# A change to a kernel

A Trainium2 kernel in Tile for eight cores. Each change is traced through the code before it is run; then its result is given, and at the end why.

## The inputs

From the reference program:

~~~python
kernel_name = 'mk_xattn_ffn_d1_seqx_r4_f7578e'
~~~

The reference program's inputs, by name, type and shape, before any split over the cores:

~~~text
x: bfloat16 [4, 512, 512]
ctx_2048: bfloat16 [4, 512, 512]
L0_ffn_Wg: bfloat16 [512, 4]
L0_ffn_bg: bfloat16 [4]
L0_ffn_W1: bfloat16 [4, 512, 2048]
L0_ffn_W2: bfloat16 [4, 2048, 512]
~~~

## The kernel

This version passes the check below.

~~~python
import contextlib
import concourse.bass as bass
import concourse.tile as tile
from concourse import mybir
from concourse.libnrt import PhysicalAddress, get_dma_mask_from_physical, logical_to_physical_core_id
F32 = mybir.dt.float32
F16 = mybir.dt.float16
BF = mybir.dt.bfloat16
ALU = mybir.AluOpType
ACT = mybir.ActivationFunctionType
AX = mybir.AxisListType
GROUPS = [list(range(8))]
def input_shard_spec():
    rows = (("core_a", "core_b"), "hbm", None)
    return {
        "x": rows,
        "ctx_2048": rows,
        "L0_ffn_W1": (("core_a", "core_b"), None, None),
        "L0_ffn_W2": (("core_a", "core_b"), None, None),
    }
N_ENG = 8
def root_of(arm):
    first = arm.logical - arm.logical % 8
    phys = logical_to_physical_core_id(first, arm.node_id_4)
    pa = PhysicalAddress.from_phys(phys)
    mask, left = 0, get_dma_mask_from_physical(arm.pa.phys, phys)
    for e in reversed(range(16)):
        if (left >> e) & 1 and mask.bit_count() < N_ENG:
            mask |= 1 << e
    return pa, mask
def kernel(tc, ins, outs):
    nc = tc.nc
    x, ctx = ins["x"], ins["ctx_2048"]
    wg, bg, w1, w2 = ins["L0_ffn_Wg"], ins["L0_ffn_bg"], ins["L0_ffn_W1"], ins["L0_ffn_W2"]
    out = outs[0]
    V, S, G, T = nc.vector, nc.scalar, nc.gpsimd, nc.tensor
    pid = V.partition_id()
    pid_all = nc.partition_id()
    with tc.sbuf_pool(name="const", bufs=1) as cp, \
         tc.sbuf_pool(name="work", bufs=2) as wp, \
         tc.psum_pool(name="pb", bufs=3) as pb, \
         tc.psum_pool(name="ps", bufs=2) as ps:
        ET = mybir.EngineType
        rall = cp.tile([32, 8, 128], BF, name="rall")
        xall = cp.tile([128, 8, 2, 512], BF, name="xall")
        slall = cp.tile([128, 8, 32], BF, name="slall")
        call = cp.tile([128, 8, 4], BF, name="call")
        exchange = contextlib.ExitStack()
        cc = exchange.enter_context(tc.collective(replica_groups=GROUPS, shared_outs=[rall[:], xall[:], slall[:], call[:]], sems=6))
        def tokens(sem, t, c0, c1):
            dst = xall[:, :, t, c0:c1]
            return dst, cc.sems[sem], cc.remote_dma_broadcast_einops(dst, xn[:, t, c0:c1], remote_sem=cc.sems[sem], repeat="R p f -> S p R f")
        with tc.manual_schedule(engines={ET.PE, ET.Activation, ET.DVE, ET.Pool}):
            xt = [cp.tile([128, 512], BF, name=f"xt{t}") for t in range(2)]
            xw = [cp.tile([128, 4, 132], BF, name=f"xw{t}") for t in range(2)]
            ct = [cp.tile([128, 512], BF, name=f"ct{t}") for t in range(2)]
            for t in range(2):
                nc.sync.dma_start(out=xt[t][:], in_=x[0, 128 * t:128 * t + 128, :])
                nc.sync.dma_start(out=ct[t][:], in_=ctx[0, 128 * t:128 * t + 128, :])
            wgb = cp.tile([128, 4, 4], BF, name="wgb")
            nc.sync.dma_start(out=wgb[:], in_=wg.rearrange("(k p) e -> p k e", p=128))
            bgb = cp.tile([128, 4], BF, name="bgb")
            nc.sync.dma_start(out=bgb[:], in_=bg[None, :].broadcast_to([128, 4]))
            w1s = cp.tile([128, 4, 2048], BF, name="w1s")
            w2s = cp.tile([128, 16, 512], BF, name="w2s")
            for k in range(4):
                nc.sync.dma_start(out=w1s[:, k, :], in_=w1[0, 128 * k:128 * (k + 1), :])
            for k in range(4):
                nc.sync.dma_start(
                    out=w2s[:, 4 * k:4 * k + 4, :],
                    in_=w2[0, 512 * k:512 * (k + 1), :].rearrange("(k p) d -> p k d", p=128))
            S.preload_act_table_set("natural_log_exp_and_others")
            zero = cp.tile([128, 512], BF, name="zero")
            V.memset(zero[:], 0.0)
            eps = cp.tile([128, 1], F32, name="eps")
            V.memset(eps[:], 1e-5)
            mhalf = cp.tile([128, 1], F32, name="mhalf")
            V.memset(mhalf[:], -0.5)
            tiny = cp.tile([128, 1], F32, name="tiny")
            V.memset(tiny[:], 1e-30)
            bd64 = cp.tile([128, 128], BF, name="bd64")
            V.memset(bd64[:], 0.0)
            for g in range(2):
                V.memset(bd64[64 * g:64 * g + 64, 64 * g:64 * g + 64], 1.0)
            lb = cp.tile([128, 1], F32, name="lb")
            V.memset(lb[:], 0.34657359027997264 * 30)
            l5 = cp.tile([128, 1], F32, name="l5")
            V.memset(l5[:], 0.34657359027997264 * 30 + 1.6094379124341003)
            c64 = cp.tile([128, 128], BF, name="c64")
            V.memset(c64[:], 1.0 / 64)
            for t in range(2):
                G.memset(xw[t][:, :, 128:132], 0.0)
            oneb = cp.tile([128, 128], BF, name="oneb")
            V.memset(oneb[:], 1.0)
            diff = cp.tile([128, 128], F32, name="diff")
            G.iota(diff[:], pattern=[[1, 128]], base=0, channel_multiplier=-1, allow_small_or_imprecise_dtypes=True)
            idb = cp.tile([128, 128], BF, name="idb")
            G.tensor_scalar(out=idb[:], in0=diff[:], scalar1=0.0, scalar2=None, op0=ALU.is_equal)
            vT = cp.tile([128, 4, 4, 65], BF, name="vT")
            G.memset(vT[:, :, :, 64:65], 1.0)
            tri = cp.tile([128, 128], BF, name="tri")
            G.tensor_scalar(out=tri[:], in0=diff[:], scalar1=0.5, scalar2=None, op0=ALU.is_gt)
            idw = cp.tile([128, 4, 132], F32, name="idw")
            G.tensor_scalar(out=idw[:, :, 0:128], in0=diff[:].unsqueeze(1).broadcast_to([128, 4, 128]), scalar1=0.0,
                            scalar2=None, op0=ALU.is_equal)
            iota = cp.tile([128, 512], BF, name="iota")
            G.iota(iota[:], pattern=[[1, 512]], base=-256, channel_multiplier=0, allow_small_or_imprecise_dtypes=True)
            iotap = cp.tile([128, 4], F32, name="iotap")
            G.iota(iotap[:], pattern=[[128, 4]], base=-256, channel_multiplier=1, allow_small_or_imprecise_dtypes=True)
            h3 = cp.tile([128, 2, 4, 4], BF, name="h3")
            ntri = cp.tile([128, 4, 4], F32, name="ntri")
            sel4 = cp.tile([32, 2, 4], F32, name="sel4")
            selb = cp.tile([32, 2, 4], F32, name="selb")
            iotan = cp.tile([128, 128], BF, name="iotan")
            ntri_b = cp.tile([128, 128], BF, name="ntri_b")
            halfb = cp.tile([128, 1], BF, name="halfb")
            iotas = cp.tile([128, 128], F32, name="iotas")
            noneb = cp.tile([128, 128], BF, name="noneb")
            cid64 = cp.tile([128, 1], F32, name="cid64")
            dm2 = cp.tile([128, 65], F16, name="dm2")
            dmn = cp.tile([128, 65], F16, name="dmn")
            stp = cp.tile([128, 65], F32, name="stp")
            iotah = cp.tile([128, 256], F16, name="iotah")
            hb32 = cp.tile([128, 32], BF, name="hb32")
            base = cp.tile([128, 16], F32, name="base")
            def pool_consts():
                G.memset(h3[:], 0.0)
                for i in range(2):
                    G.memset(hb2[:, i:i + 1], 128.0 - 256.0 * i)
                G.memset(row0[:], 0.0)
                G.memset(row0[0:1, :], 1.0)
                for i, v in enumerate((65536.0, 512.0, 8.0)):
                    G.memset(k3[:, i, :], v)
                for t in range(2):
                    G.memset(zs[t][:, 0, :], 0.0)
                G.memset(ntri[:], 0.0)
                for i in range(1, 4):
                    G.memset(ntri[:, i, 0:i], -1e-30)
                G.iota(sel4[:], pattern=[[-16, 2], [-4, 4]], base=0, channel_multiplier=1, allow_small_or_imprecise_dtypes=True)
                G.tensor_scalar(out=selb[:], in0=sel4[:], scalar1=-0.5, scalar2=None, op0=ALU.is_gt)
                G.tensor_scalar(out=sel4[:], in0=sel4[:], scalar1=3.5, scalar2=None, op0=ALU.is_lt)
                G.tensor_tensor(out=selb[:], in0=selb[:], in1=sel4[:], op=ALU.mult)
                for g in range(2):
                    G.iota(cid64[64 * g:64 * g + 64, :], pattern=[[0, 1]], base=0, channel_multiplier=1, allow_small_or_imprecise_dtypes=True)
                G.memset(stp[:], 2.0 ** -13)
                G.memset(hb32[:], 0.0)
                G.memset(base[:], 128.0)
                G.memset(base[:, 15:16], 256.0)
                G.memset(dmn[:, 64:65], 0.0)
                G.tensor_tensor(out=dmn[:, 0:64], in0=idb[:, 0:64], in1=idb[:, 64:128], op=ALU.add)
                G.tensor_scalar(out=dm2[:], in0=dmn[:], scalar1=2.0, scalar2=None, op0=ALU.mult)
                G.tensor_scalar(out=dmn[:], in0=dmn[:], scalar1=-1.0, scalar2=None, op0=ALU.mult)
                G.tensor_scalar(out=ntri_b[:], in0=tri[:], scalar1=-1.0, scalar2=None, op0=ALU.mult)
                G.memset(noneb[:], -1.0)
                G.memset(halfb[:], 0.5)
                G.tensor_scalar(out=iotas[:], in0=iota[:, 256:384], scalar1=1.0 / 128, scalar2=-(2.0 ** -21), op0=ALU.mult, op1=ALU.add)
                G.tensor_scalar(out=iotan[:], in0=iota[:, 256:384], scalar1=1.0 / 128, scalar2=None, op0=ALU.mult)
            def tile_of(shape, dt, name):
                return cp.tile(shape, dt, name=name)
            kn = [tile_of([128, 512], BF, f"kn{t}") for t in range(2)]
            qn = [tile_of([128, 512], BF, f"qn{t}") for t in range(2)]
            xT = tile_of([128, 4, 256], BF, "xT")
            st1 = [tile_of([128, 6], F32, f"st1{t}") for t in range(2)]
            mv1 = [tile_of([128, 2], F32, f"mv1{t}") for t in range(2)]
            rs1 = [tile_of([128, 1], F32, f"rs1{t}") for t in range(2)]
            sqk = [tile_of([128, 512], BF, f"sqk{t}") for t in range(2)]
            sqq = [tile_of([128, 512], BF, f"sqq{t}") for t in range(2)]
            q0 = [tile_of([128, 512], F32, f"q0{t}") for t in range(2)]
            lns = [tile_of([128, 512], F32, f"ln{i}") for i in range(4)]
            rk = [tile_of([128, 512], F32, f"rk{t}") for t in range(2)]
            rq = [tile_of([128, 512], F32, f"rq{t}") for t in range(2)]
            negm = tile_of([128, 2, 4, 2], BF, "negm")
            att = [tile_of([128, 2, 128], F32, f"att{u}") for u in range(4)]
            x1 = tile_of([128, 2, 512], F32, "x1")
            xn = tile_of([128, 2, 512], BF, "xn")
            lg = tile_of([128, 2, 4], F32, "lg")
            st2 = tile_of([128, 2, 2, 6], F32, "st2")
            mv2 = tile_of([128, 2, 2], F32, "mv2")
            rs2 = tile_of([128, 2], F32, "rs2")
            mk = tile_of([128, 2], BF, "mk")
            lpx = tile_of([128, 2, 4], F32, "lpx")
            lga = tile_of([128, 2, 4], F32, "lga")
            lgp = tile_of([128, 4, 4], F32, "lgp")
            zs = [tile_of([128, 4, 4], F32, f"zs{t}") for t in range(2)]
            k3 = tile_of([128, 3, 4], F32, "k3")
            bd4 = tile_of([128, 4, 4], F32, "bd4")
            hbase = tile_of([128, 1], F32, "hbase")
            hb2 = tile_of([128, 2], F32, "hb2")
            row0 = tile_of([128, 128], BF, "row0")
            sel = tile_of([32, 2], BF, "sel")
            wgc = idw[:, :, 128:132]
            wg3 = tile_of([128, 4, 3, 4], BF, "wg3")
            wgr = tile_of([128, 4, 4], F32, "wgr")
            cm = tile_of([128, 2, 4, 128], BF, "cm")
            wbar = tile_of([128, 1, 4], F32, "wbar")
            bgf = tile_of([128, 4], F32, "bgf")
            pay = tile_of([32, 128], BF, "pay")
            cpay = tile_of([128, 4], BF, "cpay")
            lom0 = tile_of([128, 1], F32, "lom0")
            pbf = tile_of([128, 4, 2], BF, "pbf")
            prow = tile_of([128, 4, 256], BF, "prow")
            srow = tile_of([128, 4, 256], BF, "srow")
            comb = tile_of([128, 8, 256], BF, "comb")
            def warm(tile, n, on):
                m = on.shape[-1]
                for _ in range(n):
                    T.matmul(tile[0:m, 0, :], lhsT=on, rhs=zero[0:on.shape[0], :], start=True, stop=True)
            def pse(shape, name, dt=F32):
                return ps.tile(shape, dt, name=name, tag="sm")
            def big(shape, name):
                return pb.tile(shape, F32, name=name, tag="big")
            def bn(t):
                V.bn_stats(out=st1[t][:], in_=xt[t][:])
                V.bn_aggr(out=mv1[t][:], in_=st1[t][:])
            def rstd(t):
                if t == 0:
                    S.activation(out=rs1[t][:], in_=mv1[t][:, 1:2], func=ACT.Ln, bias=eps[:])
                    S.activation(out=rs1[t][:], in_=rs1[t][:], func=ACT.Exp, scale=-0.5)
                    return
                G.tensor_scalar(out=rs1[t][:], in0=mv1[t][:, 1:2], scalar1=1e-5, scalar2=None, op0=ALU.add)
                G.tensor_tensor(out=rs1[t][:], in0=rs1[t][:], in1=mhalf[:], op=ALU.pow)
            ALL, H0, H1 = slice(0, 512), slice(0, 256), slice(256, 512)
            def sums(sq, ss, c=ALL):
                T.matmul(ss[:, c], lhsT=bd64[:], rhs=sq[:, c], start=True, stop=True)
            def ln_of(i, ss, c=ALL):
                S.activation(out=lns[i][:, c], in_=ss[:, c], func=ACT.Ln, scale=float(2.0 ** 30), bias=tiny[:])
            def exp_of(i, dst, bias, c=ALL):
                S.activation(out=dst[:, c], in_=lns[i][:, c], func=ACT.Exp, scale=-0.5, bias=bias[:])
            def center(E, t, c=ALL):
                E.tensor_scalar(out=q0[t][:, c], in0=xt[t][:, c], scalar1=mv1[t][:, 0:1], scalar2=rs1[t][:], op0=ALU.subtract, op1=ALU.mult)
            def qsq(t, c):
                V.tensor_tensor(out=sqq[t][:, c], in0=q0[t][:, c], in1=q0[t][:, c], op=ALU.mult)
            def pool_fin(dst, r, src, floor):
                G.tensor_scalar(out=r, in0=r, scalar1=floor, scalar2=None, op0=ALU.min)
                G.tensor_tensor(out=dst, in0=r, in1=src, op=ALU.mult)
            def kfin(E, t):
                if E is G:
                    return pool_fin(kn[t][:], rk[t][:], ct[t][:], 1e12)
                E.scalar_tensor_tensor(out=kn[t][:], in0=rk[t][:], scalar=1e12, in1=ct[t][:], op0=ALU.min, op1=ALU.mult)
            def qfin(E, t, c=ALL):
                if E is G:
                    return pool_fin(qn[t][:, c], rq[t][:, c], q0[t][:, c], 5e12)
                E.scalar_tensor_tensor(out=qn[t][:, c], in0=rq[t][:, c], scalar=5e12, in1=q0[t][:, c], op0=ALU.min, op1=ALU.mult)
            def trans(src, name):
                tp = pse([128, 4, 128], name, BF)
                for k in range(4):
                    T.transpose(tp[:, k, :], src[:, 128 * k:128 * k + 128], idb[:])
                return tp
            def trans_x():
                tp = pb.tile([128, 4, 256], BF, name="tpx", tag="big")
                for t in range(2):
                    for k in range(4):
                        T.transpose(tp[:, k, 128 * t:128 * t + 128], xt[t][:, 128 * k:128 * k + 128], idb[:])
                return tp
            def v_evac(t, tp):
                V.tensor_copy(out=vT[:, :, 2 * t:2 * t + 2, 0:64], in_=tp[:].rearrange("p k (h d) -> p k h d", h=2))
            def scores(u, i, n=0):
                t, qj = u // 2, 2 * (u % 2) + i
                sp = big([128, 2, 512], "sp")
                warm(sp, n, zero[:, 0:128])
                for h in range(2):
                    hs = slice(64 * h, 64 * h + 64)
                    T.matmul(sp[:, h, :], lhsT=qn[t][hs, 128 * qj:128 * qj + 128], rhs=kn[t][hs, :], start=True, stop=True)
                return sp
            def smax(u, i, sp):
                t, qj = u // 2, 2 * (u % 2) + i
                V.tensor_reduce(out=negm[:, t, qj, :], in_=sp[:], axis=AX.X, op=ALU.max, negate=True)
            def maxrow(u, E):
                t, qh = u // 2, u % 2
                mp = pse([128, 256], "mp")
                for h in range(2):
                    hs = slice(64 * h, 64 * h + 64)
                    for j in range(2):
                        T.matmul(mp[hs, 128 * j:128 * j + 128], lhsT=negm[:, t, 2 * qh + j, h:h + 1].broadcast_to([128, 64]),
                                 rhs=idb[:], start=True, stop=True)
                mt = wp.tile([128, 256], BF, name="mt")
                if E is S:
                    S.copy(out=mt[:], in_=mp[:])
                else:
                    V.tensor_copy(out=mt[:], in_=mp[:])
                return mt
            def wtile(n=0):
                sp = big([128, 2, 2, 256], "st")
                wfill(sp, n)
                return sp
            def wfill(sp, n):
                warm(sp[:].rearrange("p h k q -> p h (k q)"), n, zero[:, 0:128])
            def weights(u, kp, mt, sp=None):
                t, qh = u // 2, u % 2
                sp = sp or wtile()
                for k in range(2):
                    kk = 128 * (2 * kp + k)
                    for h in range(2):
                        hs = slice(64 * h, 64 * h + 64)
                        T.matmul(sp[:, h, k, :], lhsT=kn[t][hs, kk:kk + 128], rhs=qn[t][hs, 256 * qh:256 * qh + 256],
                                 start=True, stop=False)
                    for h in range(2):
                        hs = slice(64 * h, 64 * h + 64)
                        T.matmul(sp[:, h, k, :], lhsT=c64[hs, :], rhs=mt[hs, :], start=False, stop=True)
                return sp
            def expo(sp):
                sm = wp.tile([128, 2, 2, 256], BF, name="smT", bufs=4)
                S.activation(out=sm[:], in_=sp[:], func=ACT.Exp)
                return sm
            def values(u, half, sm, ov):
                t = u // 2
                for n in range(8):
                    h, j, k = n // 4, n // 2 % 2, n % 2
                    T.matmul(ov[:, j, h, :], lhsT=sm[:, h, k, 128 * j:128 * j + 128],
                             rhs=vT[:, 2 * half + k, 2 * t + h, :], start=(half == 0 and n == 0), stop=(half == 1 and n == 7))
            def atts(u, ov):
                rd = wp.tile([128, 2, 2, 1], F32, name="rd")
                V.reciprocal(out=rd[:], in_=ov[:, :, :, 64:65])
                V.tensor_tensor(out=att[u][:].rearrange("p j (h d) -> p j h d", h=2), in0=ov[:, :, :, 0:64],
                                in1=rd[:].broadcast_to([128, 2, 2, 64]), op=ALU.mult)
            def rows(u, xp=None):
                t, qh = u // 2, u % 2
                xp = pse([128, 2, 132], "xp")[:] if xp is None else xp
                T.matmul(xp, lhsT=idb[:], rhs=xw[t][:, 2 * qh:2 * qh + 2, :], start=True, stop=False)
                for j in range(2):
                    T.matmul(xp[:, j, :], lhsT=att[u][:, j, :], rhs=idw[:, 2 * qh + j, :], start=False, stop=(j == 1))
                return xp
            def bn2(u, xp):
                V.bn_stats(out=st2[:, u // 2, u % 2, :], in_=xp[:, :, 0:128])
            def lsum(u, xp):
                V.tensor_reduce(out=lgp[:, u, :], in_=xp[:, :, 128:132].rearrange("p j e -> p e j"), axis=AX.X, op=ALU.add)
            def lpre(t):
                V.tensor_tensor(out=lga[:, t, :], in0=lgp[:, 2 * t, :], in1=lpx[:, t, :], op=ALU.add)
            def lpost(t):
                V.tensor_tensor(out=lga[:, t, :], in0=lgp[:, 2 * t + 1, :], in1=lga[:, t, :], op=ALU.add)
            def x1c(u, xp):
                t, qh = u // 2, u % 2
                S.copy(out=x1[:, t, 256 * qh:256 * qh + 256].rearrange("p (j c) -> p j c", j=2), in_=xp[:, :, 0:128])
            def rstd2(t):
                V.bn_aggr(out=mv2[:, t, :], in_=st2[:, t, :, :])
                S.activation(out=rs2[:, t:t + 1], in_=mv2[:, t, 1:2], func=ACT.Ln, bias=eps[:])
                S.activation(out=rs2[:, t:t + 1], in_=rs2[:, t:t + 1], func=ACT.Exp, scale=-0.5)
            def logits_x(lq):
                for t in range(2):
                    for j in range(4):
                        T.matmul(lq[:, t, 0:12], lhsT=xT[:, j, 128 * t:128 * t + 128],
                                 rhs=wg3[:, j].rearrange("p k e -> p (k e)"), start=(j == 0), stop=(j == 3))
                V.tensor_reduce(out=lpx[:], in_=lq[:, :, 0:12].rearrange("p t (k e) -> p t e k", k=3), axis=AX.X, op=ALU.add)
            def gate(t):
                lgt = lg[:, t, :]
                nmx = wp.tile([128, 1], F32, name="nmx")
                em = wp.tile([128, 4], F32, name="em")
                c1 = wp.tile([128, 4, 4], F32, name="c1")
                rk_ = wp.tile([128, 4], F32, name="rk_")
                sm = wp.tile([128, 1], F32, name="sm")
                t3 = wp.tile([128, 3, 4], F32, name="t3")
                z = zs[t]
                d4 = wp.tile([128, 4, 4], F32, name="d4")
                def pre():
                    lgt_ = lga[:, t, :]
                    V.tensor_tensor(out=d4[:], in0=lgt_.unsqueeze(1).broadcast_to([128, 4, 4]),
                                    in1=lgt_.unsqueeze(2).broadcast_to([128, 4, 4]), op=ALU.subtract)
                ops = [
                    lambda: V.scalar_tensor_tensor(out=lgt, in0=lga[:, t, :], scalar=rs2[:, t:t + 1], in1=bgf[:], op0=ALU.mult, op1=ALU.add),
                    lambda: V.scalar_tensor_tensor(out=c1[:], in0=d4[:], scalar=rs2[:, t:t + 1], in1=bd4[:], op0=ALU.mult, op1=ALU.add),
                    lambda: V.tensor_reduce(out=nmx[:], in_=lgt, axis=AX.X, op=ALU.max, negate=True),
                    lambda: V.tensor_tensor(out=c1[:], in0=c1[:], in1=ntri[:], op=ALU.is_gt),
                    lambda: V.tensor_reduce(out=rk_[:], in_=c1[:], axis=AX.X, op=ALU.add),
                ]
                def expg():
                    S.activation(out=em[:], in_=lgt, func=ACT.Exp, bias=nmx[:])
                ops2 = [
                    lambda: V.scalar_tensor_tensor(out=em[:], in0=rk_[:], scalar=1.5, in1=em[:], op0=ALU.is_lt, op1=ALU.mult, accum_out=sm[:]),
                    lambda: V.reciprocal(out=sm[:], in_=sm[:]),
                    lambda: V.scalar_tensor_tensor(out=t3[:], in0=em[:].unsqueeze(1).broadcast_to([128, 3, 4]), scalar=sm[:], in1=k3[:],
                                                   op0=ALU.mult, op1=ALU.add),
                    lambda: V.tensor_tensor(out=z[:, 1:4, :], in0=t3[:], in1=k3[:], op=ALU.subtract),
                    lambda: V.tensor_tensor(out=h3[:, t, :, 0:3].rearrange("p e k -> p k e"), in0=z[:, 1:4, :], in1=z[:, 0:3, :], op=ALU.subtract),
                ]
                return pre, ops, expg, ops2
            def mix(a, b):
                for i in range(max(len(a), len(b))):
                    for o in (a, b):
                        if i < len(o):
                            o[i]()
            def cmask(t, e):
                if t == 0:
                    return S.activation(out=cm[:, t, e, :], in_=iotas[:], func=ACT.Sign, scale=-1.0, bias=zs[t][:, 3, e:e + 1])
                V.tensor_scalar(out=cm[:, t, e, :], in0=iotan[:], scalar1=zs[t][:, 3, e:e + 1], scalar2=None, op0=ALU.is_le)
            def normed(t):
                G.tensor_scalar(out=xn[:, t, :], in0=x1[:, t, :], scalar1=mv2[:, t, 0:1], scalar2=rs2[:, t:t + 1],
                                op0=ALU.subtract, op1=ALU.mult)
            jk = big([128, 2, 512], "jk")
            V.memset(lom0[:], -(2.0 ** -7) - 2.0 ** -21)
            warm(jk, 7, zero[:, 0:128])
            S.activation(out=sqk[0][:], in_=ct[0][:], func=ACT.Square)
            bn(0)
            rstd(0)
            S.activation(out=sqk[1][:], in_=ct[1][:], func=ACT.Square)
            V.bn_stats(out=st1[1][:], in_=xt[1][:])
            center(V, 0, H0)
            V.bn_aggr(out=mv1[1][:], in_=st1[1][:])
            rstd(1)
            center(G, 1)
            qsq(0, H0)
            center(V, 0, H1)
            qsq(0, H1)
            ss = pse([128, 512], "ssk0")
            sums(sqk[0], ss)
            ln_of(0, ss)
            exp_of(0, rk[0], lb)
            warm(jk, 2, zero[:, 0:128])
            sqa = pse([128, 512], "sqa")
            sums(sqq[0], sqa, H0)
            for k in range(4):
                T.matmul(jk[:, 1, 0:4], lhsT=oneb[:], rhs=wgb[:, k, :], start=(k == 0), stop=(k == 3))
            ln_of(1, sqa, H0)
            exp_of(1, rq[0], l5, H0)
            kfin(V, 0)
            warm(jk, 2, zero[:, 0:128])
            sqb = pse([128, 512], "sqb")
            sums(sqq[0], sqb, H1)
            ln_of(1, sqb, H1)
            exp_of(1, rq[0], l5, H1)
            ssk = pse([128, 512], "ssk1")
            sums(sqk[1], ssk)
            warm(jk, 3, zero[:, 0:128])
            qfin(V, 0, H0)
            V.tensor_scalar(out=wbar[:, 0, :], in0=jk[:, 1, 0:4], scalar1=1.0 / 512, scalar2=None, op0=ALU.mult)
            V.tensor_tensor(out=wgc, in0=wgb[:], in1=wbar[:].broadcast_to([128, 4, 4]), op=ALU.subtract)
            V.tensor_copy(out=bgf[:], in_=bgb[:])
            ln_of(2, ssk)
            S.activation(out=sqq[1][:], in_=q0[1][:], func=ACT.Square)
            exp_of(2, rk[1], lb)
            sa = scores(0, 0)
            smax(0, 0, sa)
            sb = scores(0, 1)
            qfin(G, 0, H1)
            smax(0, 1, sb)
            ss = pse([128, 512], "ssq1")
            sums(sqq[1], ss)
            ln_of(3, ss)
            sa = scores(1, 0)
            kfin(G, 1)
            smax(1, 0, sa)
            tp = trans(ct[0], "tpc0")
            w00 = wtile()
            wfill(w00, 1)
            exp_of(3, rq[1], l5)
            mt = maxrow(0, S)
            S.copy(out=vT[:, :, 0:2, 0:64], in_=tp[:].rearrange("p k (h d) -> p k h d", h=2))
            sb = scores(1, 1)
            weights(0, 0, mt, w00)
            e00 = expo(w00)
            qfin(V, 1, H0)
            qfin(G, 1, H1)
            for t in range(2):
                G.tensor_copy(out=xw[t][:, :, 0:128], in_=xt[t][:].rearrange("p (k c) -> p k c", k=4))
            smax(1, 1, sb)
            w01 = weights(0, 1, mt)
            e01 = expo(w01)
            sa = scores(2, 0)
            smax(2, 0, sa)
            tp = trans(ct[1], "tpc1")
            mt1 = maxrow(1, S)
            S.copy(out=vT[:, :, 2:4, 0:64], in_=tp[:].rearrange("p k (h d) -> p k h d", h=2))
            sb = scores(2, 1)
            w10 = weights(1, 0, mt1)
            e10 = expo(w10)
            smax(2, 1, sb)
            ov0 = pse([128, 2, 2, 65], "ov")
            values(0, 0, e00, ov0)
            values(0, 1, e01, ov0)
            atts(0, ov0)
            sa = scores(3, 0)
            smax(3, 0, sa)
            G.tensor_copy(out=wg3[:, :, 0, :], in_=wgc)
            G.tensor_tensor(out=wgr[:], in0=wgc, in1=wg3[:, :, 0, :], op=ALU.subtract)
            G.tensor_copy(out=wg3[:, :, 1, :], in_=wgr[:])
            G.tensor_tensor(out=wg3[:, :, 2, :], in0=wgr[:], in1=wg3[:, :, 1, :], op=ALU.subtract)
            pool_consts()
            G.tensor_tensor(out=bd4[:], in0=bgf[:].unsqueeze(1).broadcast_to([128, 4, 4]), in1=bgf[:].unsqueeze(2).broadcast_to([128, 4, 4]),
                            op=ALU.subtract)
            mt2 = maxrow(2, S)
            w11 = weights(1, 1, mt1)
            e11 = expo(w11)
            sb = scores(3, 1)
            smax(3, 1, sb)
            xp0 = rows(0)
            x1c(0, xp0)
            bn2(0, xp0)
            lsum(0, xp0)
            w20 = weights(2, 0, mt2)
            e20 = expo(w20)
            w21 = weights(2, 1, mt2)
            e21 = expo(w21)
            mt3 = maxrow(3, V)
            ov1 = pse([128, 2, 2, 65], "ov")
            values(1, 0, e10, ov1)
            values(1, 1, e11, ov1)
            atts(1, ov1)
            V.tensor_copy(out=sel[:], in_=selb[:, :, bass.ds(pid // 2, 1)].rearrange("p t o -> p (t o)"))
            V.tensor_copy(out=hbase[:], in_=hb2[:, bass.ds(pid % 2, 1)])
            G.tensor_scalar(out=iotah[:], in0=iota[:, 256:512], scalar1=hbase[:], scalar2=1000.0, op0=ALU.subtract, op1=ALU.subtract)
            G.tensor_scalar(out=hb32[:, 0:16], in0=hbase[:].broadcast_to([128, 16]), scalar1=1.0 / 128, scalar2=None, op0=ALU.mult)
            w30 = weights(3, 0, mt3)
            e30 = expo(w30)
            w31 = weights(3, 1, mt3)
            e31 = expo(w31)
            ov2_ = pse([128, 2, 2, 65], "ov")
            values(2, 0, e20, ov2_)
            values(2, 1, e21, ov2_)
            atts(2, ov2_)
            tp = trans_x()
            V.tensor_copy(out=xT[:], in_=tp[:])
            xpt = big([128, 2, 512], "xpt")
            ov3 = pse([128, 2, 2, 65], "ov")
            xp1 = rows(1, xpt[:, 0, 0:264].rearrange("p (j c) -> p j c", j=2))
            values(3, 0, e30, ov3)
            bn2(1, xp1)
            lsum(1, xp1)
            rstd2(0)
            values(3, 1, e31, ov3)
            atts(3, ov3)
            xpu = big([128, 2, 512], "xpu")
            xp2 = rows(2, xpu[:, 0, 0:264].rearrange("p (j c) -> p j c", j=2))
            jk2 = big([128, 2, 512], "jk2")
            logits_x(jk2)
            x1c(1, xp1)
            bn2(2, xp2)
            lsum(2, xp2)
            pre0, g0, expg0, h0 = gate(0)
            pre1, g1, expg1, h1 = gate(1)
            lpre(0)
            lpre(1)
            xp3 = rows(3)
            warm(jk2, 7, idb[:])
            normed(0)
            sent = [tokens(1, 0, 0, 384)]
            bn2(3, xp3)
            lpost(0)
            lsum(3, xp3)
            rstd2(1)
            pre0()
            lpost(1)
            g0[0]()
            g0[1]()
            pre1()
            g0[2]()
            V.tensor_copy(out=mk[:], in_=mv2[:, 1, :])
            warm(jk2, 6, mk[:])
            expg0()
            x1c(2, xp2)
            g0[3]()
            g1[0]()
            g1[1]()
            g1[2]()
            expg1()
            g0[4]()
            g1[3]()
            h0[0]()
            g1[4]()
            h0[1]()
            h1[0]()
            h0[2]()
            h1[1]()
            h0[3]()
            h1[2]()
            h0[4]()
            h1[3]()
            h1[4]()
            x1c(3, xp3)
            S.copy(out=pbf[:, :, 0], in_=zs[0][:, 3, :])
            normed(1)
            for e in range(4):
                cmask(0, e)
            S.copy(out=pbf[:, :, 1], in_=zs[1][:, 3, :])
            hp = pse([32, 128], "hp", BF)
            T.transpose(hp[:], h3[:].rearrange("p t e k -> p (t e k)"), idb[:])
            V.tensor_copy(out=pay[:], in_=hp[:])
            warm(jk2, 2, zero[:, 0:128])
            for e in range(4):
                cmask(1, e)
            cn = pse([128, 4], "cn")
            for e in range(4):
                for t in range(2):
                    T.matmul(cn[:, e:e + 1], lhsT=cm[:, t, e, :], rhs=(halfb if t == 0 else oneb)[:, 0:1], start=(t == 0), stop=(t == 1))
            V.tensor_copy(out=cpay[:], in_=cn[:])
            for i in range(2):
                bp = pse([128, 2, 256], "bp")
                for e in range(2):
                    for t in range(2):
                        T.matmul(bp[:, e, 128 * t:128 * t + 128], lhsT=pbf[:, 2 * i + e, t:t + 1].broadcast_to([128, 128]), rhs=idb[:],
                                 start=True, stop=True)
                S.copy(out=prow[:, 2 * i:2 * i + 2, :], in_=bp[:])
        stk = cp.tile([128, 16], F32, name="stk")
        xe = cp.tile([128, 32], BF, name="xe")
        xc = cp.tile([128, 33], BF, name="xc")
        V.memset(xc[:, 0:1], 0.0)
        offi = cp.tile([128, 12], mybir.dt.int32, name="offi")
        far = cp.tile([128, 16], F32, name="far")
        mine = cp.tile([128, 16], F32, name="mine")
        slb = cp.tile([128, 32], BF, name="slb")
        ordered = {ET.PE, ET.Activation, ET.DVE}
        with exchange:
            n1 = cc.remote_dma_broadcast_einops(rall[:], pay[:], remote_sem=cc.sems[0], repeat="R p f -> S p R f")
            n4 = cc.remote_dma_broadcast_einops(call[:], cpay[:], remote_sem=cc.sems[3], repeat="R p f -> S p R f")
            sent += [tokens(4, 0, 384, 512), tokens(5, 1, 0, 512)]
            cc.wait_inc(cc.sems[0], n1, acquire=[rall[:]])
            cc.wait_inc(cc.sems[3], n4, acquire=[call[:]])
            for dst, sem, n in sent:
                cc.wait_inc(sem, n, acquire=[dst])
            with tc.manual_schedule(engines=ordered):
                rep = [pb.tile([128, 2, 512], F32, name=f"rep{t}", tag="big")[:, 0, :] for t in range(2)]
                for t in range(2):
                    for g in range(2):
                        T.matmul(rep[t][64 * g:64 * g + 64, :], lhsT=sel[:, t:t + 1].broadcast_to([32, 64]),
                                 rhs=rall[:, 4 * g:4 * g + 4, :].rearrange("p r f -> p (r f)"), start=True, stop=True)
                bits = (7, 13, 19)
                dv = [None, jk2[:, 1, :], None, None]
                def zeroed(d):
                    T.matmul(d, lhsT=zero[:, 0:128], rhs=zero[:], start=True, stop=False)
                lo = None
                for r in range(3):
                    step = 2.0 ** -bits[r]
                    if r == 0:
                        cd0 = wp.tile([128, 1], F32, name="cd0")
                        ind = wp.tile([128, 1], BF, name="ind")
                        V.tensor_reduce(out=cd0[:], in_=call[:, :, bass.ds(pid // 2, 1)].rearrange("p r o -> p o r"), axis=AX.X, op=ALU.add)
                        V.tensor_scalar(out=ind[:], in0=cd0[:], scalar1=-0.5, scalar2=None, op0=ALU.is_ge)
                        lom = lom0
                        pre = wp.tile([128, 1], F32, name="pre")[:]
                    else:
                        cd = wp.tile([128, 1], F16, name="cd")
                        jd = wp.tile([128, 512], BF, name="jd")
                        V.tensor_scalar(out=jd[:], in0=rep[0], scalar1=cand[:], scalar2=None,
                                        op0=ALU.is_ge, op1=ALU.add, accum_out=cd[:])
                        ca = wp.tile([128, 1], F16, name="ca")
                        ja = wp.tile([128, 512], BF, name="ja")
                        with nc.allow_low_precision(reason="whole numbers of at most 512"):
                            S.activation(out=ja[:], in_=rep[1], func=ACT.Sign, scale=-1.0, bias=cand[:], accum_out=ca[:])
                        if r == 2:
                            lo = wp.tile([128, 1], F32, name="lo")
                            V.scalar_tensor_tensor(out=lo[:], in0=cid64[:], scalar=-step, in1=cand[:], op0=ALU.mult, op1=ALU.add)
                        lom = wp.tile([128, 1], F32, name="lom")
                        V.tensor_scalar(out=lom[:], in0=lo[:], scalar1=-step, scalar2=None, op0=ALU.add)
                        pre = stp[:, 64:65]
                    if r == 2:
                        V.tensor_scalar(out=stk[:], in0=stk[:], scalar1=lom[:], scalar2=1.0 / step, op0=ALU.subtract, op1=ALU.mult)
                    else:
                        V.scalar_tensor_tensor(out=pre, in0=cid64[:], scalar=2.0 ** -bits[r + 1], in1=lom[:],
                                               op0=ALU.mult, op1=ALU.add)
                    if r == 0:
                        cnt = ps.tile([128, 1], F32, name="cnt", tag="sm")
                        T.matmul(cnt[:], lhsT=oneb[:], rhs=ind[:], start=True, stop=True)
                        tk = ps.tile([128, 16], F32, name="tk", tag="sm")
                        for i in range(8):
                            T.matmul(tk[:, 2 * i:2 * i + 2], lhsT=rall[:, i, :], rhs=sel[:], start=True, stop=True)
                        warm(jk2, 3, ind[:].broadcast_to([128, 128]))
                        cand = wp.tile([128, 1], F32, name="cand")
                        V.scalar_tensor_tensor(out=cand[:], in0=cnt[:], scalar=step, in1=pre, op0=ALU.mult, op1=ALU.add)
                        lo = wp.tile([128, 1], F32, name="lo")
                        V.scalar_tensor_tensor(out=lo[:], in0=cnt[:], scalar=step, in1=lom[:], op0=ALU.mult, op1=ALU.add)
                    else:
                        cm_ = ps.tile([128, 65], F32, name="cm_", tag="sm")
                        T.matmul(cm_[:], lhsT=cd[:].broadcast_to([128, 128]), rhs=dm2[:], start=True, stop=False)
                        T.matmul(cm_[:], lhsT=ca[:].broadcast_to([128, 128]), rhs=dmn[:], start=False, stop=True)
                        jc = wp.tile([128, 65], F32, name="jc")
                        if r == 1:
                            cand = wp.tile([128, 1], F32, name="cand")
                            V.scalar_tensor_tensor(out=jc[:], in0=cm_[:], scalar=-0.5, in1=stp[:], op0=ALU.is_ge, op1=ALU.mult,
                                                   accum_out=cand[:])
                            S.copy(out=stk[:], in_=tk[:])
                            zeroed(dv[1])
                            warm(jk2, 2, jd[:, 0:128])
                        else:
                            cnt = wp.tile([128, 1], F32, name="cntd")
                            V.tensor_scalar(out=jc[:, 0:64], in0=cm_[:, 0:64], scalar1=-0.5, scalar2=None, op0=ALU.is_ge,
                                            op1=ALU.add, accum_out=cnt[:])
                glu = wp.tile([128, 1], F32, name="glu")
                S.activation(out=glu[:], in_=cnt[:], func=ACT.Gelu)
                V.tensor_scalar(out=xe[:, 0:16], in0=stk[:], scalar1=-1.0, scalar2=cnt[:], op0=ALU.add, op1=ALU.is_ge)
                V.tensor_scalar(out=xe[:, 16:32], in0=stk[:], scalar1=cnt[:], scalar2=None, op0=ALU.is_ge)
                V.tensor_tensor_scan(out=xc[:, 1:33], data0=oneb[:, 0:32], data1=xe[:], initial=0.0, op0=ALU.mult, op1=ALU.add)
                dp = [pb.tile([128, 2, 512], F32, name=f"dp{d}", tag="big") for d in (2, 3)]
                for d in (2, 3):
                    dv[d] = dp[d - 2][:, 0, :]
                    zeroed(dv[d])
                dv[0] = ps.tile([128, 512], F32, name="dp0", tag="sm")[:]
                zeroed(dv[0])
                pc = dp[0][:, 1, 0:32]
                pp = ps.tile([128, 32], F32, name="pp", tag="sm")[:]
                T.matmul(pc, lhsT=oneb[:], rhs=hb32[:], start=True, stop=False)
                for x in (pc, pp):
                    T.matmul(x, lhsT=oneb[:], rhs=xc[:, 0:32], start=(x is pp), stop=False)
                    T.matmul(x[:, 0:16], lhsT=noneb[:], rhs=xc[:, 16:17].broadcast_to([128, 16]), start=False, stop=False)
                    T.matmul(x[:, 16:32], lhsT=noneb[:], rhs=xc[:, 0:16], start=False, stop=(x is pc))
                T.matmul(pp, lhsT=tri[:], rhs=xe[:], start=False, stop=False)
                T.matmul(pp[:, 16:32], lhsT=ntri_b[:], rhs=xe[:, 0:16], start=False, stop=True)
                warm(jk2, 1, xe[:])
                for t, c0 in ((0, 0), (0, 384), (1, 0)):
                    T.matmul(jk2[:, 0, 0:64], lhsT=xall[:, 0, t, c0:c0 + 128], rhs=zero[:, 0:64], start=True, stop=True)
                isin = wp.tile([128, 16], F32, name="isin")
                slot = wp.tile([128, 16], F32, name="slot")
                bt = wp.tile([128, 12], F32, name="bt")
                V.tensor_scalar(out=bt[:], in0=pc[:, 18:30], scalar1=512.0, scalar2=None, op0=ALU.min)
                V.scalar_tensor_tensor(out=isin[:], in0=pp[:, 16:32], scalar=512.0, in1=xe[:, 16:32], op0=ALU.is_lt, op1=ALU.mult)
                V.tensor_scalar(out=slot[:], in0=pp[:, 16:32], scalar1=512.0, scalar2=None, op0=ALU.min)
                V.tensor_tensor(out=base[:, 2:14], in0=bt[:], in1=pc[:, 2:14], op=ALU.add)
                V.tensor_tensor(out=slot[:], in0=slot[:], in1=pp[:, 0:16], op=ALU.add)
                V.tensor_tensor(out=isin[:], in0=isin[:], in1=xe[:, 0:16], op=ALU.max)
                V.tensor_scalar(out=offi[:], in0=base[:, 2:14], scalar1=0.0, scalar2=384.0, op0=ALU.max, op1=ALU.min)
                V.scalar_tensor_tensor(out=far[:], in0=slot[:], scalar=-1000.0, in1=isin[:], op0=ALU.add, op1=ALU.mult)
                _, offs = nc.values_load_multi_w_load_instructions(
                    offi[0:1, :], engines=[ET.PE], min_val=0, max_val=384,
                    skip_runtime_bounds_check_because="clamped to 0..384 when computed")
                oh = cp.tile([128, 16, 256], BF, name="oh")
                fixed = {0: (128, 128), 1: (128, 256), 14: (128, 256), 15: (256, 128)}
                def onehot(c):
                    w = fixed[c][1] if c in fixed else 128
                    if c in (2, 0):
                        V.tensor_scalar(out=oh[:, c, 0:w], in0=iotah[:, 0:w], scalar1=base[:, c:c + 1], scalar2=far[:, c:c + 1],
                                        op0=ALU.add, op1=ALU.is_equal)
                    else:
                        V.tensor_scalar(out=oh[:, c, 0:w], in0=iotah[:, 0:w], scalar1=mine[:, c:c + 1], scalar2=None, op0=ALU.is_equal)
                onehot(2)
                V.tensor_tensor(out=mine[:], in0=far[:], in1=base[:], op=ALU.subtract)
                for c in (0, 3, 1):
                    onehot(c)
                V.tensor_scalar(out=slb[:, 0:16], in0=far[:], scalar1=744.0, scalar2=256.0, op0=ALU.add, op1=ALU.min)
                blk = wp.tile([128, 16], F32, name="blk")
                V.tensor_scalar(out=blk[:], in0=slot[:], scalar1=128.0, scalar2=None, op0=ALU.is_ge)
                V.scalar_tensor_tensor(out=slb[:, 16:32], in0=slot[:], scalar=256.0, in1=blk[:], op0=ALU.is_ge, op1=ALU.add)
            n3 = cc.remote_dma_broadcast_einops(slall[:], slb[:], remote_sem=cc.sems[2], repeat="R p f -> S p R f")
            cc.wait_inc(cc.sems[2], n3, acquire=[slall[:]])
        with tc.manual_schedule(engines=ordered):
            for c in range(4, 16):
                onehot(c)
            xs = cp.tile([128, 4, 256], BF, name="xs")
            def gather(c, d):
                c0, w = fixed[c] if c in fixed else (offs[c - 2], 128)
                T.matmul(dv[d][:, bass.ds(c0, w)], lhsT=xall[:, c // 2, c % 2, 128 * d:128 * d + 128], rhs=oh[:, c, 0:w],
                         start=False, stop=(c == 13))
            for i, c in enumerate(range(2, 10)):
                for d in range(4):
                    gather(c, d)
                    if d == 3:
                        gather(i // 4, i % 4)
            own = slall[:].rearrange("p (e h) c -> p e h c", h=2)[:, :, 0, :]
            sls = wp.tile([128, 4, 2], BF, name="sls")
            V.tensor_copy(out=sls[:], in_=own[:, :, bass.ds(pid * 2, 2)])
            sbk = wp.tile([128, 4, 2], BF, name="sbk")
            V.tensor_copy(out=sbk[:], in_=own[:, :, bass.ds(pid * 2 + 16, 2)])
            bp = [ps.tile([128, 512], F32, name="bp", tag="sm")[:], jk2[:, 0, :]]
            bv = [p.rearrange("p (b c) -> p b c", b=2) for p in bp]
            blki = cp.tile([128, 8], mybir.dt.int32, name="blki")
            slo = wp.tile([128, 4, 2], BF, name="slo")
            T.matmul(bp[0][:, 0:8], lhsT=row0[:], rhs=sbk[:].rearrange("p e t -> p (e t)"), start=True, stop=True)
            V.tensor_copy(out=blki[:], in_=bp[0][:, 0:8])
            V.scalar_tensor_tensor(out=slo[:].rearrange("p e t -> p (e t)"), in0=bp[0][:, 0:8], scalar=-128.0,
                                   in1=sls[:].rearrange("p e t -> p (e t)"), op0=ALU.mult, op1=ALU.add)
            for d in range(4):
                for c in (10, 14, 11, 15, 12, 13):
                    gather(c, d)
                (V.tensor_copy if d % 2 == 0 else S.copy)(out=xs[:, d, :], in_=dv[d][:, 128:384])
            for e in range(4):
                for t in range(2):
                    T.matmul(bv[e // 2][:, e % 2, 128 * t:128 * t + 128], lhsT=slo[:, e, t:t + 1].broadcast_to([128, 128]), rhs=idb[:],
                             start=True, stop=True)
            hT = cp.tile([128, 16, 256], BF, name="hT")
            def ffn1(g):
                hp = ps.tile([128, 2, 256], F32, name="hp", tag="sm")
                for i in range(2):
                    ht = 128 * (2 * g + i)
                    for k in range(4):
                        T.matmul(hp[:, i, :], lhsT=w1s[:, k, ht:ht + 128], rhs=xs[:, k, :], start=(k == 0), stop=(k == 3))
                S.activation(out=hT[:, 2 * g:2 * g + 2, :], in_=hp[:], func=ACT.Gelu)
            ffn1(0)
            for i in range(2):
                V.tensor_copy(out=srow[:, 2 * i:2 * i + 2, :], in_=bv[i])
            for w in range(2):
                for e in range(4):
                    V.scalar_tensor_tensor(out=comb[:, 2 * e + w, :], in0=srow[:, e, :], scalar=iotap[:, w:w + 1], in1=prow[:, e, :],
                                           op0=ALU.is_equal, op1=ALU.mult)
            for g in range(1, 8):
                ffn1(g)
        ov2 = out[:, :, :].flatten().rearrange("(r t p d) -> p r t d", r=8, t=2, p=128)
        parts = [(0, 0, 256), (1, 0, 256), (0, 256, 256), (1, 256, 128), (1, 384, 128)]
        yh = [cp.tile([128, w], BF, name=f"y{i}") for i, (s, c0, w) in enumerate(parts)]
        yall = [cp.tile([128, 8, 2, 256], BF, name=f"yall{h}") for h in range(2)]
        pieces = [(0, 0, 256), (1, 0, 256), (0, 256, 256), (1, 256, 256)]
        fo = [cp.tile([128, w], BF, name=f"fo{i}") for i, (t, c0, w) in enumerate(pieces)]
        oall = [cp.tile([128, 8, w], BF, name=f"oall{i}") for i, (t, c0, w) in enumerate(pieces)]
        ns = len(parts)
        with tc.collective(replica_groups=GROUPS, sems=ns + len(pieces) + 1,
                           shared_outs=[y[:] for y in yall] + [o[:] for o in oall]) as cc:
            for i, (s, c0, w) in enumerate(parts):
                yp = ps.tile([128, w], F32, name="yp", tag="sm")
                for k in range(16):
                    T.matmul(yp[:], lhsT=hT[:, k, 128 * s:128 * s + 128],
                             rhs=w2s[:, k, c0:c0 + w], start=(k == 0), stop=(k == 15))
                V.tensor_copy(out=yh[i][:], in_=yp[:])
                dst = yall[c0 // 256][:, :, s, c0 % 256:c0 % 256 + w]
                n = cc.remote_dma_broadcast_einops(dst, yh[i][:], remote_sem=cc.sems[i], repeat="R p f -> S p R f")
                cc.wait_inc(cc.sems[i], n, acquire=[dst])
            _, blks = nc.values_load_multi_w_load_instructions(
                blki[0:1, :], engines=[ET.PE], min_val=0, max_val=2,
                skip_runtime_bounds_check_because="a sum of two comparisons")
            for i, (t, c0, w) in enumerate(pieces):
                yv = yall[c0 // 256][:].rearrange("p r s f -> p (r s) f")
                op = ps.tile([128, w], F32, name="op", tag="sm")
                for e in range(4):
                    for k in range(2):
                        T.matmul(op[:], lhsT=comb[:, 2 * e + k, 128 * t:128 * t + 128],
                                 rhs=yv[:, bass.ds(blks[2 * e + t] + (4 * e + k), 1), :].rearrange("p c f -> p (c f)"),
                                 start=(e == 0 and k == 0), stop=(e == 3 and k == 1))
                V.tensor_tensor(out=fo[i][:], in0=op[:], in1=x1[:, t, c0:c0 + w], op=ALU.add)
            sends = [(0, 0, 64), (0, 64, 128), (1, 0, 128), (2, 0, 128), (3, 0, 128)]
            for arm in tc.SwitchCoreId([mybir.EngineType.Pool]):
                rank = arm.logical % 8
                pa, mask = root_of(arm)
                for j, (i, p0, p1) in enumerate(sends):
                    if rank:
                        cc.remote_dma(oall[i][p0:p1, rank, :], fo[i][p0:p1, :], remote_sem=cc.sems[ns + j],
                                      pid=pa.pnc, routing_id=pa.rid, dma_engine_mask=mask)
                if rank == 0:
                    for j, (i, p0, p1) in enumerate(sends):
                        cc.wait_inc(cc.sems[ns + j], 7 * N_ENG, acquire=[oall[i][p0:p1]])
        with tc.If(pid_all == 0):
            def own(eng, i):
                t, c0, w = pieces[i]
                eng.dma_start(out=ov2[:, 0, t, c0:c0 + w], in_=fo[i][:])
            def received(eng, j):
                i, p0, p1 = sends[j]
                t, c0, w = pieces[i]
                eng.dma_start(out=ov2[p0:p1, 1:8, t, c0:c0 + w], in_=oall[i][p0:p1, 1:8, :])
            own(nc.sync, 0)
            own(nc.scalar, 1)
            received(nc.sync, 0)
            received(nc.scalar, 1)
            received(nc.sync, 2)
            own(nc.scalar, 2)
            received(nc.scalar, 3)
            own(nc.sync, 3)
            received(nc.sync, 4)
~~~

## The check

Each version is built for the chip and then run in the instruction-level simulator with its race detector on. The run must end, and the outputs must be finite and agree with the reference within bounds. A version can fail by a data race, a semaphore race, a deadlock, NaN or inf, wrong values, a read of memory that it has not written, or a refusal by the build. The simulator fills memory that was never written with NaN and refuses most reads of bytes that still belong to an earlier tile. Tile gives a tile its slot at its first write; tiles of one tag take their slots in the order in which the code first writes them, while other ready work may be reordered; a deadlock over slots is found when the kernel is built.

## Change 1, to the kernel above

~~~diff
--- before.py
+++ after.py
@@ -796,7 +796,8 @@
                              rhs=w2s[:, k, c0:c0 + w], start=(k == 0), stop=(k == 15))
                 V.tensor_copy(out=yh[i][:], in_=yp[:])
                 dst = yall[c0 // 256][:, :, s, c0 % 256:c0 % 256 + w]
-                n = cc.remote_dma_broadcast_einops(dst, yh[i][:], remote_sem=cc.sems[i], repeat="R p f -> S p R f")
+                if i < ns - 1:
+                    n = cc.remote_dma_broadcast_einops(dst, yh[i][:], remote_sem=cc.sems[i], repeat="R p f -> S p R f")
                 cc.wait_inc(cc.sems[i], n, acquire=[dst])
             _, blks = nc.values_load_multi_w_load_instructions(
                 blki[0:1, :], engines=[ET.PE], min_val=0, max_val=2,
@@ -814,6 +815,7 @@
             for arm in tc.SwitchCoreId([mybir.EngineType.Pool]):
                 rank = arm.logical % 8
                 pa, mask = root_of(arm)
+                cc.remote_dma_broadcast_einops(dst, yh[ns - 1][:], remote_sem=cc.sems[ns - 1], repeat="R p f -> S p R f")
                 for j, (i, p0, p1) in enumerate(sends):
                     if rank:
                         cc.remote_dma(oall[i][p0:p1, rank, :], fo[i][p0:p1, :], remote_sem=cc.sems[ns + j],
~~~

### Trace

1. The diff, hunk by hunk.
 - Hunk 1: in the `parts` loop the send of `yh[i]` is put under `if i < ns - 1`. With `ns = 5` it runs for i = 0..3. `cc.wait_inc(cc.sems[i], n, acquire=[dst])` still runs for i = 0..4. It touches `yall[1]`, `cc.sems[4]` and the Python name `n`.
 - Hunk 2: the send of `yh[4]` into `dst` with `cc.sems[4]` goes to the head of each arm of `tc.SwitchCoreId([mybir.EngineType.Pool])`, before the `remote_dma` calls that carry `fo`.

2. Names and indices. After the loop `dst` keeps its value from i = 4: `parts[4] = (1, 384, 128)`, so `dst = yall[1][:, :, 1, 128:256]`, shape [128, 8, 128]. The source `yh[4]` is [128, 128], written by `V.tensor_copy(out=yh[i][:], in_=yp[:])` in the last trip. Bytes and shapes match the old send, and no new tile or PSUM slot appears. This closes.

3. The stale `n`. Trip 0: `n` comes from the send of a 256-wide part and sem 0 is waited on. Trip 2: 256 wide, sem 2. Trip 3: `(1, 256, 128)`, `n` is that of a 128-wide send. Trip 4: no send, so sem 4 is waited on with trip 3's `n`. The two parts have the same shape, [128, 128] to [128, 8, 128], and the same `repeat`. Is the target the right one? The helper that computes `n` is not printed, but equal arguments in shape leave no reason for a different count. The suspicion of a wrong count closes on `parts[3]` and `parts[4]` both having w = 128.

4. Who increments sem 4 before the wait? Old order per core: send of part 4, then the wait. New order: the wait for sem 4, then `values_load`, then the four `pieces`, then the arms, then the send. All eight cores run this same program, so no peer sends part 4 earlier. Before any arm is entered, part 4 has added nothing to sem 4 on any core.

5. Can the arm be entered while that wait is open? The arms are switched on Pool alone, and inside one of them stands `cc.wait_inc(cc.sems[ns + j], 7 * N_ENG, ...)` for rank 0. An arm that only Pool enters can hold only work for Pool, so `wait_inc` appears to be an instruction of Pool's stream. The one for sem 4 is then ahead of the switch on that same stream. The send inside the arm sits behind a wait that only that send, on some core, can satisfy.

6. Suppose instead that the outer wait were placed elsewhere, or that ready work were moved across it. Does the send get out then? The arm is control flow, and such a block is scheduled as one unit whose contents are not interleaved with outside instructions. The same unit sends `fo[i]`. `fo[1]` is already affected: piece 3, `(1, 256, 256)`, and piece 2, `(0, 256, 256)`, read `yall[1]` through `yv[:, bass.ds(blks[...] + ..., 1), :]`, all 256 columns, with a dynamic block index. So both need `acquire=[dst]` of part 4. `fo[2]` and `fo[3]` come from those matmuls, and rows of both are sent in the arm. Thus unit needs `fo[3]`, which needs the matmul, which needs the acquire, which needs sem 4, which needs the unit. The cycle remains.

7. Correction to step 6: `fo[0]` and `fo[1]` read `yall[0]` only, since c0 is 0 there; `fo[1]` is not affected. Of the `fo` tiles, only `fo[2]` and `fo[3]` are affected.

8. A further edge: the late send names `dst` as its destination after matmuls that read it. If the local write is ordered after those reads, the cycle closes once more without the arm. How the shared destination is tracked is not printed, so nothing rests on this.

9. Other places. Sems 0..3 keep send before wait. `cc.sems[ns + j]` uses 5..9 of the 10 allocated, so no overlap with sem 4. A broadcast helper called inside a per-core arm might meet a builder check; no printed line decides that. `received` and `own` come after the collective and cannot all finish if it hangs. The Trainium skill lists an unsatisfiable set of semaphore waits among the usual causes of kernel hangs.

10. Weighing. The certain fault is that all eight cores wait for part 4 before any core sends it. No data is read early, because the acquire still guards `dst`, so wrong values or NaN need a wait that is passed, and it is not. A builder refusal of the nested broadcast is possible but unsupported. The forecast is a deadlock, found either at build or when the simulator stops.

Verdict before the run: it deadlocks (chance of passing: 5 in 100).

### Result

The version deadlocked.

~~~text
concourse.bass_interp.DeadlockException: Deadlock detected!
 Core 2 deadlocked waiting for Sem114 (DVE_88), sem=159 is_ge 161 in instruction I-13141
 Core 2 deadlocked waiting for Sem97 (barrier_Pool_Activation_PE_DVE_SP_release), sem=0 is_ge 1 in instruction I-8572
~~~

## Why change 1 failed

Another version passed the same check. Against the failing version:

~~~diff
--- before.py
+++ after.py
@@ -780,7 +780,7 @@
             for g in range(1, 8):
                 ffn1(g)
         ov2 = out[:, :, :].flatten().rearrange("(r t p d) -> p r t d", r=8, t=2, p=128)
-        parts = [(0, 0, 256), (1, 0, 256), (0, 256, 256), (1, 256, 128), (1, 384, 128)]
+        parts = [(0, 0, 256), (1, 0, 256), (0, 256, 128), (0, 384, 128), (1, 256, 128), (1, 384, 128)]
         yh = [cp.tile([128, w], BF, name=f"y{i}") for i, (s, c0, w) in enumerate(parts)]
         yall = [cp.tile([128, 8, 2, 256], BF, name=f"yall{h}") for h in range(2)]
         pieces = [(0, 0, 256), (1, 0, 256), (0, 256, 256), (1, 256, 256)]
@@ -796,8 +796,7 @@
                              rhs=w2s[:, k, c0:c0 + w], start=(k == 0), stop=(k == 15))
                 V.tensor_copy(out=yh[i][:], in_=yp[:])
                 dst = yall[c0 // 256][:, :, s, c0 % 256:c0 % 256 + w]
-                if i < ns - 1:
-                    n = cc.remote_dma_broadcast_einops(dst, yh[i][:], remote_sem=cc.sems[i], repeat="R p f -> S p R f")
+                n = cc.remote_dma_broadcast_einops(dst, yh[i][:], remote_sem=cc.sems[i], repeat="R p f -> S p R f")
                 cc.wait_inc(cc.sems[i], n, acquire=[dst])
             _, blks = nc.values_load_multi_w_load_instructions(
                 blki[0:1, :], engines=[ET.PE], min_val=0, max_val=2,
@@ -815,7 +814,6 @@
             for arm in tc.SwitchCoreId([mybir.EngineType.Pool]):
                 rank = arm.logical % 8
                 pa, mask = root_of(arm)
-                cc.remote_dma_broadcast_einops(dst, yh[ns - 1][:], remote_sem=cc.sems[ns - 1], repeat="R p f -> S p R f")
                 for j, (i, p0, p1) in enumerate(sends):
                     if rank:
                         cc.remote_dma(oall[i][p0:p1, rank, :], fo[i][p0:p1, :], remote_sem=cc.sems[ns + j],
~~~

The late send stands inside the `tc.SwitchCoreId([mybir.EngineType.Pool])` arms, together with the sends of `fo[i]`. `cc.wait_inc(cc.sems[i], n, acquire=[dst])` executes nothing; later readers of `dst` wait. For i = 4, `dst` is `yall[1][:, :, 1, 128:256]`. The matmuls of pieces 2 and 3 (c0 = 256) read `yall[1]`, so PE stops until `cc.sems[4]` fills, and the adds that write `fo[2]` and `fo[3]` cannot run.

The message shows a wait for DVE 161 with 159 reached: two DVE instructions short, which matches those two adds. I-13141 waits for both. `fo[3]` waits for part 4, and part 4 is sent only beyond a wait of Pool's that itself needs part 4. The `barrier_Pool_Activation_PE_DVE_SP_release` line is likely a consequence.

Rule: the `acquire=` semantics and the block-as-a-unit rule, settled facts of the tools.

Restoring the send in the loop and removing the one in the arm cures the cycle. Splitting `parts` is unrelated. A chip would hang too, since the waits are real; the skill lists unsatisfiable waits as a hang cause (not run).

The trace in hindsight. A wrong mechanism came first; steps 6 and 7 reach the blocked `fo[2]` and `fo[3]`, which 161 minus 159 supports.

Step 5 is false: "`wait_inc` appears to be an instruction of Pool's stream". It executes nothing and holds no engine; the blocked reads are PE's. Step 6's "`fo[1]` is already affected" is false, as step 7 says: c0 is 0.

Step 10's "before any core sends it" is not shown for rank 0, whose arm sends no `fo`. Missing sends from the other ranks suffice anyway.

Step 3 rested on an unprinted helper; its equal count is sound. Step 9's builder refusal is settled: the program was built and simulated. Step 8's edge stays open.

To carry over. When a send moves into a per-core arm, list everything that arm needs before it can be entered, and check that none of it reads a buffer whose acquire waits for that same send.
